# A change to a kernel

A Trainium2 kernel in Tile. Each change is traced through the code before it is run; then its result is given, and at the end why.

## The inputs

The reference program's inputs, by name, type and shape:

~~~text
x: float32 [3125, 256]
src: int32 [103125]
dst: int32 [103125]
L0_gnn_Wq: float32 [256, 256]
L0_gnn_Wk: float32 [256, 256]
L0_gnn_Wv: float32 [256, 256]
L0_gnn_ln_g: float32 [256]
L0_gnn_ln_b: float32 [256]
L0_gnn_W1: float32 [256, 1024]
L0_gnn_b1: float32 [1024]
L0_gnn_alpha: float32 [1024]
L0_gnn_W2: float32 [1024, 256]
L0_gnn_b2: float32 [256]
L0_mix_Wqkv: float32 [768, 256]
L0_mix_bqkv: float32 [768]
L0_mix_Wproj: float32 [256, 256]
L0_mix_bproj: float32 [256]
L0_mix_temperature: float32 [1, 8, 1, 1]
L0_ffn_Wr: float32 [256, 8]
L0_ffn_br: float32 [8]
L0_ffn_ln_g: float32 [8, 256]
L0_ffn_ln_b: float32 [8, 256]
L0_ffn_W1: float32 [8, 256, 1024]
L0_ffn_b1: float32 [8, 1024]
L0_ffn_W2: float32 [8, 1024, 256]
L0_ffn_b2: float32 [8, 256]
~~~

## The kernel

This version passes the check below. Parts that the changes do not touch are left out, as marked.

~~~python
import heapq
import math
from contextlib import ExitStack
import numpy as np
import concourse.bass as bass
import concourse.tile as tile
from concourse import mybir
from concourse._compat import with_exitstack
F32 = mybir.dt.float32
BF16 = mybir.dt.bfloat16
F16 = mybir.dt.float16
I32 = mybir.dt.int32
I16 = mybir.dt.int16
AF = mybir.ActivationFunctionType
OP = mybir.AluOpType
AX = mybir.AxisListType
SP = mybir.EngineType.SP
P = 128
N, F = 3125, 256
NT = 25
NP = NT * P
NL = N - (NT - 1) * P
E = 103125
EC = 806
EP = P * EC
BC, BW = 4, 202
EB = P * BC * BW
SENT = NP
GH, GD = 4, 64
MH, MD = 8, 32
HP = MH // 2
NQ = 17 * MD
RM = 4 * P
NF = RM + 16 + MD + 1
NE, HID = 8, 1024
NM = HID // P
SLOTS = (64, 44, 42, 40, 39, 38, 37, 36, 36, 35, 35, 34, 33, 33, 32, 32, 31, 30, 30, 29, 28, 27, 26, 25, 23)
SM = max(SLOTS)
NB = 65
CH = 8
RING = 4
LC = 4
BIG = 4096
NEG = -3.0e38
MINIT = -1.0e38
MSCALE = float(MD) ** 0.25
SWITCH = 8.0
UNIT, PHI = 4, 3
URGENT = {}
QUEUE = 4.0
BANKS = (2, 2, 2, 2)
P4 = 2
WBUF, HBUF = 4, 8
PRICE = ({"DVE": 1.0, "Pool": 1.0}, {"DVE": 8.0, "ACT": 1.0, "Pool": 5.0}, {"DVE": 3.0, "ACT": 1.0})
WORK, WRT = 17400, 3400
STAGES = ((2, 2),) + ((2,),) * 9 + ((1,),) * 3
CAP = 4096
SPARE = NE * CAP - P
WR = 2 * HID + NM + 4
FX = F + 2
def expert_tiles(stages):
    tiles, n = [], 0
    for s in stages:
        n += 2 * P * sum(s)
        tiles.append(max(0, -(-(n - NE * (P - 1)) // P)) - sum(tiles))
    tiles[-1] = (2 * N + NE * (P - 1)) // P - sum(tiles[:-1])
    return tiles
TILES = expert_tiles(STAGES)
NSTAGE = len(STAGES)
# ... lines 70 to 94 left out
    one = np.zeros((P, 1), np.float32)
# ... lines 96 to 98 left out
ENGINES = ("PE", "DVE", "ACT", "Pool", "SP")
PITCH = {F32: 4, I32: 4, BF16: 2, F16: 2, I16: 2}
LAT = {(e, f): 0.37 if f == "PE" else 0.2 if e == "PE" else 0.08 if (e, f) == ("Pool", "DVE") else 0.14
       for e in ENGINES for f in ENGINES}
class Op:
    def __init__(self, eng, cost, fn, reads, writes, move=0.0, table=None, bank=None):
        self.ways = [[(eng, cost, [fn])]]
        self.reads, self.writes, self.move, self.table, self.bank = reads, writes, move, table, bank
        self.member, self.skip = None, ()
        self.start, self.succ, self.left, self.bias = None, [], 0, 0.0
class Plan:
    def __init__(self, tc):
        self.tc, self.ops, self.part = tc, [], None
    def engine(self, name, real):
        plan = self
        class Noted:
            def __getattr__(self, op):
                return lambda *args, **kw: plan.note(name, op, real, args, kw)
        return Noted()
    @staticmethod
    def span(ap):
        t, size, off = ap.tensor, PITCH[ap.dtype], ap.offset
        dims = [list(d) for d in ap.ap]
        p0, p1 = 0, 1
        if getattr(t, "_space", None) in (bass.MemoryType.SB, bass.MemoryType.PSUM):
            pitch, n = dims[0]
            dims = dims[1:]
            p0, off = divmod(off, pitch)
            p1 = p0 + n
        end = off + sum((n - 1) * abs(s) for s, n in dims) + 1
        return t.name, p0, p1, off * size, end * size
    def note(self, eng, op, real, args, kw):
        outs, ins = [], []
        for i, v in list(enumerate(args)) + list(kw.items()):
            if isinstance(v, bass.IndirectOffsetOnAxis):
                ins.append(v.ap)
            elif isinstance(v, bass.AP):
                (outs if i == "out" or (i == 0 and "out" not in kw) else ins).append(v)
        o = outs[0]
        n = max(math.prod(v.shape[1:]) for v in outs + ins)
        move, table, bank = 0.0, None, None
        if "dma" in op:
            side = o if kw.get("out_offset") is None else kw["in_"]
            move = math.prod(side.shape) * PITCH[side.dtype] / 360e3
            cost = 1.04 if eng == "Pool" else 0.06
# ... lines 144 to 152 left out
        elif eng == "ACT":
# ... lines 154 to 156 left out
            if op == "activation":
                table = {AF.Exp: "exp", AF.Gelu: "gelu"}.get(args[2])
        elif eng == "DVE":
            cost = 0.065 + n * (0.53e-3 if op in ("tensor_copy", "memset") else 1.05e-3)
        else:
            cost = 0.15 + n * (0.165 if kw.get("op") == OP.pow else 0.85e-3 if op == "memset" else 1.66e-3)
        self.add(Op(eng, cost, lambda: getattr(real, op)(*args, **kw), [self.span(v) for v in ins],
                    [self.span(v) for v in outs], move, table, bank))
    def add(self, op):
        op.bias = URGENT.get(self.part, 0.0)
        self.ops.append(op)
    def either(self, price, *ways):
        first = None
        for w in ways:
            k = len(self.ops)
            w()
            ops = self.ops[k:]
            del self.ops[k:]
            if first is None:
                first = ops[0]
                ops[0].ways, way = [], ops[0].ways
                ops[0].steps = way[0]
            steps = []
            for o in ops:
                (eng, cost, fns), = o.ways[0] if o.ways else o.steps
                if steps and steps[-1][0] == eng:
                    steps[-1] = (eng, steps[-1][1] + cost, steps[-1][2] + fns)
                else:
                    steps.append((eng, cost, fns))
                if o is not first:
                    first.reads, first.writes = first.reads + o.reads, first.writes + o.writes
            first.ways.append(steps)
        first.price, first.bank = price, None
        self.ops.append(first)
    def apart(self, member, skip):
        op, tc = self.ops[-1], self.tc
        op.member, op.skip = member, skip
        ((e, cost, (fn,)),), = op.ways
        def issue():
            ins = fn().ins
            for k in skip:
                tc.declare_no_dep(ins, group=k, reason="other rows")
            tc.add_to_no_dep_group(member, ins)
        op.ways = [[(e, cost, [issue])]]
    def depend(self):
        ops = self.ops
        written = {w[0] for o in ops for w in o.writes}
        seen, banks = {}, {}
        for i, o in enumerate(ops):
            before = {}
            for rw, spans in ((0, o.reads), (1, o.writes)):
                for t, p0, p1, a, b in spans:
                    if t not in written:
                        continue
                    keep = []
                    for e in seen.get(t, ()):
                        j, w, q0, q1, c, d, member = e
                        hit = j != i and p0 < q1 and q0 < p1 and a < d and c < b and member not in o.skip
                        if hit and (rw or w):
                            before[j] = before.get(j, True) and bool(rw)
                        if not (rw and hit and p0 <= q0 and q1 <= p1 and a <= c and d <= b):
                            keep.append(e)
                    keep.append((i, rw, p0, p1, a, b, o.member))
                    seen[t] = keep
            if o.bank:
                if o.bank in banks:
                    before.setdefault(banks[o.bank], True)
                banks[o.bank] = i
            o.left = len(before)
            for j, free in before.items():
                ops[j].succ.append((i, free))
        self.level = [0.0] * len(ops)
        for i in range(len(ops) - 1, -1, -1):
            o = ops[i]
            own = min(sum(x[1] for x in w) for w in o.ways) + (o.move + 2.0 if o.move else 0.0)
            self.level[i] = own + max((self.level[j] + self.lat(o, ops[j], o.ways[0][-1][0], free)
                                       for j, free in o.succ), default=0.0)
    @staticmethod
    def lat(o, p, eng, free):
        if len(p.ways) > 1:
            return 0.14
        to = p.ways[0][0][0]
        return 0.0 if eng == to and not o.move and (free or eng == "PE") else LAT[eng, to]
    def order(self):
        ops = self.ops
# ... lines 242 to 247 left out
        def avail(i, step=0):
            if not step:
                ways = ops[i].ways
                chosen[i] = ways[0] if len(ways) == 1 else min(
                    ways, key=lambda w: max(free[w[0][0]] - now, 0.0) + load[w[0][0]]
                    + sum(c * ops[i].price[e] for e, c, _ in w))
            e, cost, _ = chosen[i][step]
            load[e] += cost
            heapq.heappush(ready[e], (prio[i], i, step))
# ... lines 257 to 307 left out
    def issue(self):
        with self.tc.manual_schedule():
            for _, fns in self.order():
                for fn in fns:
                    fn()
class Tiles:
    def __init__(self, pool=None, bufs=1, block=None):
        self.pool, self.bufs, self.block, self.at, self.rings = pool, bufs, block, 0, {}
    def tile(self, shape, dtype, name, bufs=None, room=None):
        w = -(-math.prod((room or shape)[1:]) * PITCH[dtype] // 32) * 8
        if name not in self.rings:
            made = []
            for i in range(bufs or self.bufs):
                if self.block is None:
                    made.append(self.pool.tile([P, w], F32, name=f"{name}_{i}"))
                else:
                    made.append(self.block[:, self.at:self.at + w])
                    self.at += w
            self.rings[name] = (made, [0])
        made, turn = self.rings[name]
        turn[0] += 1
        return shaped(made[(turn[0] - 1) % len(made)], shape, dtype)
class Banks:
    def __init__(self, banks):
        self.banks, self.turn = banks, 0
    def tile(self, shape, dtype, name=None):
        self.turn += 1
        return shaped(self.banks[(self.turn - 1) % len(self.banks)], shape, dtype)
def shaped(v, shape, dtype):
    if dtype != F32:
        v = v.bitcast(dtype)
    v = v[:shape[0], :math.prod(shape[1:])]
    if len(shape) > 2:
        names = "abcde"[:len(shape) - 1]
        v = v.rearrange(f"p ({' '.join(names)}) -> p {' '.join(names)}", **dict(zip(names, shape[1:])))
    return v
@with_exitstack
def gps_layer(ctx, tc, a, out):
    nc = tc.nc
    V, S, G, T = nc.vector, nc.scalar, nc.gpsimd, nc.tensor
    dma = nc.sync.dma_start
    adma = nc.scalar.dma_start
    PS = bass.MemoryType.PSUM
    cst = ctx.enter_context(tc.tile_pool(name="cst", bufs=1))
    dram = ctx.enter_context(tc.tile_pool(name="dram", bufs=1, space=bass.MemoryType.DRAM))
    def rows_to_all(dst_ap, v, n, offset=0):
        dma(dst_ap, bass.AP(tensor=v.tensor, offset=v.offset + offset, ap=[[0, P], [1, n]]))
    kv_tab = dram.tile([NP, 2 * F], F32, name="kv_tab")
    qx_tab = dram.tile([NP, 2 * F], F32, name="qx_tab")
    qn_tab = dram.tile([NP, F], F32, name="qn_tab")
    kd_tab = dram.tile([NP, MH * 48], F32, name="kd_tab")
    v1_tab = dram.tile([NP, MH * 33], F32, name="v1_tab")
    mx_tab = dram.tile([NP, F], F32, name="mx_tab")
    st_tab = dram.tile([NP, 8 + F], F32, name="st_tab")
    csr = dram.tile([EB + 64, 1], I32, name="csr")
    sd = dram.tile([EB, 1], I32, name="sd")
    src_pad = dram.tile([EP, 1], I32, name="src_pad")
    dst_pad = dram.tile([EP, 1], I32, name="dst_pad")
    nxt_tab = dram.tile([NP + P, 1], I32, name="nxt_tab")
    xs_tab = dram.tile([NE * CAP, FX], F32, name="xs_tab")
    acc_tab = dram.tile([N + P, F], F32, name="acc_tab")
    def rows(tab, t, n=1):
        return tab[t * P:(t + n) * P, :].rearrange("(t p) f -> p t f", p=P)
    def by_row(ap):
        return bass.IndirectOffsetOnAxis(ap=ap, axis=0)
    colmp = cst.tile([P, P], I32, name="colmp")
    G.iota(colmp, pattern=[[1, P]], base=0, channel_multiplier=-1)
    iota_i = cst.tile([P, P], I32, name="iota_i")
    G.iota(iota_i, pattern=[[1, P]], base=0, channel_multiplier=0)
    ident = cst.tile([P, P], F32, name="ident")
    V.tensor_scalar(ident, colmp, 0.0, None, op0=OP.is_equal)
    ident_b = cst.tile([P, P], BF16, name="ident_b")
    V.tensor_copy(ident_b, ident)
    iota_f = cst.tile([P, P], F32, name="iota_f")
    V.tensor_copy(iota_f, iota_i)
    before = cst.tile([P, P], BF16, name="before")
    V.tensor_scalar(before, colmp, 0.0, None, op0=OP.is_gt)
    ones = cst.tile([P, P], BF16, name="ones")
    V.memset(ones, 1.0)
    nhalf = cst.tile([P, 16], F32, name="nhalf")
    V.memset(nhalf, -0.5)
    pn = cst.tile([P, NT], I32, name="pn")
    pdeg = cst.tile([P, NT], F32, name="pdeg")
    poff = cst.tile([P, NT], F32, name="poff")
    poff_i = cst.tile([P, NT], I32, name="poff_i")
    slots = cst.tile([P, NT], F32, name="slots")
    nmore = cst.tile([1, 1], I32, name="nmore")
    def stats(pool, xs, name):
        k = len(xs)
        bs, mv, ve, rs = (pool.tile([P, max(k, 2)] + d, F32, name=name + x)[:, :k]
                          for x, d in (("_bs", [6]), ("_mv", [2]), ("_ve", []), ("_rs", [])))
        for i, v in enumerate(xs):
            V.bn_stats(bs[:, i, :], v)
            V.bn_aggr(mv[:, i, :], bs[:, i, :])
        V.tensor_scalar(ve, mv[:, :, 1], 1e-5, None, op0=OP.add)
        G.tensor_tensor(rs, ve, nhalf[:, :k], op=OP.pow)
        return mv, rs
    def normalize(o, v, mv, rs, i):
        V.tensor_scalar(o, v, mv[:, i, 0:1], rs[:, i:i + 1], op0=OP.subtract, op1=OP.mult)
    xp = ExitStack()
    X = xp.enter_context(tc.tile_pool(name="xp", bufs=1)).tile([P, NT, F], F32, name="X")
    dst, src = a["dst"], a["src"]
    nflag = cst.tile([1, 1], I32, name="nflag")
    nsort = cst.tile([1, 1], I32, name="nsort")
    with tc.tile_pool(name="ck", bufs=1) as ck, tc.tile_pool(name="ckp", bufs=1, space=PS) as ckp:
        D = ck.tile([P, EC + 1], I32, name="D")
# ... lines 414 to 417 left out
        pad = ck.tile([1, EB + 64 - E], I32, name="pad")
        V.memset(pad, SENT)
        padz = ck.tile([1, EB + 64 - E], I32, name="padz")
# ... lines 421 to 430 left out
        viol = ck.tile([P, EC], BF16, name="viol")
        V.tensor_tensor(viol, D[:, :EC], D[:, 1:], op=OP.is_gt)
        vmx = ck.tile([P, 1], BF16, name="vmx")
        V.tensor_reduce(vmx, viol, AX.X, OP.max)
        v_ps = ckp.tile([1, 1], F32, name="v_ps")
        T.matmul(v_ps, vmx, ones[:, :1], start=True, stop=True)
        vany = ck.tile([1, 1], F32, name="vany")
# ... lines 438 to 441 left out
    with tc.tile_pool(name="ep", bufs=1) as ep, tc.tile_pool(name="eo", bufs=2) as eo, \
            tc.tile_pool(name="eps", bufs=1, space=PS) as eps:
        with tc.For_i(0, unsorted, 1):
            dma(dst_pad.rearrange("(p e) o -> p (e o)", e=EC), sd[:EP, :].rearrange("(p e) o -> p (e o)", e=EC))
            dma(src_pad.rearrange("(p e) o -> p (e o)", e=EC), csr[:EP, :].rearrange("(p e) o -> p (e o)", e=EC))
            D = ep.tile([P, EC], I32, name="D")
            dma(D, sd[:EP, :].rearrange("(p e) o -> p (e o)", e=EC))
            tmp_i = ep.tile([P, EC], I32, name="tmp_i")
            hi = ep.tile([P, EC], BF16, name="hi")
            lo = ep.tile([P, EC], BF16, name="lo")
            V.tensor_scalar(tmp_i, D, 7, None, op0=OP.arith_shift_right)
            V.tensor_copy(hi, tmp_i)
            tmp_j = ep.tile([P, EC], I32, name="tmp_j")
            V.tensor_scalar(tmp_j, D, P - 1, None, op0=OP.bitwise_and)
            V.tensor_copy(lo, tmp_j)
            iota_b = ep.tile([P, P], BF16, name="iota_b")
            V.tensor_copy(iota_b, iota_f)
            h_ps = eps.tile([P, NT], F32, name="h_ps")
            CB = 31
            for c in range(0, EC, CB):
                oh_lo = eo.tile([P, CB, P], BF16, name="oh_lo")
                oh_hi = eo.tile([P, CB, NT], BF16, name="oh_hi")
# ... lines 464 to 469 left out
            deg = ep.tile([P, NT], F32, name="deg")
            V.tensor_copy(deg, h_ps)
            bef_f = ep.tile([P, P], F32, name="bef_f")
            V.tensor_copy(bef_f, before)
            one_f = ep.tile([P, P], F32, name="one_f")
            V.memset(one_f, 1.0)
            cum_ps = eps.tile([P, NT], F32, name="h_ps")
            T.matmul(cum_ps, bef_f, deg, start=True, stop=True)
            cum = ep.tile([P, NT], F32, name="cum")
            V.tensor_copy(cum, cum_ps)
            tot_ps = eps.tile([P, NT], F32, name="h_ps")
            T.matmul(tot_ps, one_f, deg, start=True, stop=True)
            tot = ep.tile([P, NT], F32, name="tot")
# ... lines 483 to 485 left out
            while s < NT:
                nrun = ep.tile([P, NT], F32, name=f"run{s}")
# ... lines 488 to 491 left out
            off = ep.tile([P, NT], F32, name="off")
            V.tensor_tensor(off, run, tot, op=OP.subtract)
            V.tensor_tensor(off, off, cum, op=OP.add)
            off_i = ep.tile([P, NT], I32, name="off_i")
# ... lines 496 to 498 left out
            ei = ep.tile([1, P], I32, name="ei")
# ... lines 500 to 502 left out
    with tc.tile_pool(name="so", bufs=1) as so:
        with tc.For_i(0, rounds, 1) as i:
            earlier = so.tile([P, P], F32, name="earlier")
            V.tensor_scalar(earlier, colmp, 0.0, None, op0=OP.is_lt)
            dcol = so.tile([P, 1], I32, name="dcol")
            scol = so.tile([P, 1], I32, name="scol")
            drow = so.tile([P, P], I32, name="drow")
# ... lines 510 to 512 left out
            dcf = so.tile([P, 1], F32, name="dcf")
            V.tensor_copy(dcf, dcol)
            drf = so.tile([P, P], F32, name="drf")
            V.tensor_copy(drf, drow)
            eq = so.tile([P, P], F32, name="eq")
            V.tensor_scalar(eq, drf, dcf, None, op0=OP.is_equal)
            cnt = so.tile([P, 1], F32, name="cnt")
            V.tensor_reduce(cnt, eq, AX.X, OP.add)
            eqb = so.tile([P, P], F32, name="eqb")
            V.tensor_tensor(eqb, eq, earlier, op=OP.mult)
            rank = so.tile([P, 1], F32, name="rank")
            V.tensor_reduce(rank, eqb, AX.X, OP.add)
            nx = so.tile([P, 1], I32, name="nx")
            G.indirect_dma_start(out=nx, out_offset=None, in_=nxt_tab[:, :], in_offset=by_row(dcol[:, :1]))
            nxf = so.tile([P, 1], F32, name="nxf")
            V.tensor_copy(nxf, nx)
            pos = so.tile([P, 1], I32, name="pos")
            V.tensor_tensor(pos, nxf, rank, op=OP.add)
            new = so.tile([P, 1], I32, name="new")
            V.tensor_tensor(new, nxf, cnt, op=OP.add)
            more = so.tile([P, 1], F32, name="more")
            V.tensor_scalar(more, rank, 1.0, cnt, op0=OP.add, op1=OP.is_lt)
            V.tensor_scalar(more, more, float(2 * BIG), dcf, op0=OP.mult, op1=OP.add)
            keep = so.tile([P, 1], I32, name="keep")
# ... lines 537 to 541 left out
    with tc.tile_pool(name="ip", bufs=1) as ip, tc.tile_pool(name="aw", bufs=1) as aw, \
            tc.tile_pool(name="at", bufs=2) as at, tc.tile_pool(name="ips", bufs=1, space=PS) as ips, \
            tc.tile_pool(name="aps", bufs=2, space=PS) as aps, tc.tile_pool(name="tps", bufs=2, space=PS) as tps:
        lasts = ip.tile([P, BC], I32, name="lasts")
        with nc.allow_non_contiguous_dma(reason="one word per block"):
            dma(lasts, sd.rearrange("(p c w) o -> p c (w o)", c=BC, w=BW)[:, :, BW - 1])
        lastf = ip.tile([P, BC], F32, name="lastf")
        V.tensor_copy(lastf, lasts)
        node16 = ip.tile([P, NP], I16, name="node16")
        G.iota(node16, pattern=[[1, NP]], base=0, channel_multiplier=0)
        node = ip.tile([P, NT], F32, name="node")
        nodei = ip.tile([P, NT], I32, name="nodei")
        G.iota(nodei, pattern=[[P, NT]], base=0, channel_multiplier=1)
        V.tensor_copy(node, nodei)
        r_ps = ips.tile([P, NT], F32, name="i_ps")
        after = [ip.tile([P, NP], BF16, name=f"after{c}") for c in range(BC)]
# ... lines 558 to 562 left out
        rf = ip.tile([P, NT], F32, name="rf")
        V.tensor_copy(rf, r_ps)
        ri = ip.tile([P, NT], I32, name="ri")
        V.tensor_copy(ri, rf)
        blk = ip.tile([P, NT, BW], I32, name="blk")
# ... lines 568 to 570 left out
        off = ip.tile([P, NT + 1], F32, name="off")
        V.memset(off[:, NT:], float(E))
        cnt = ip.tile([P, NT], F32, name="cnt")
        for b in range(0, NT, 5):
            lt = ip.tile([P, 5, BW], BF16, name="lt", bufs=2)
# ... lines 576 to 578 left out
        up = ip.tile([P, P], F32, name="up")
        V.tensor_scalar(up, colmp, -1.0, None, op0=OP.is_equal)
        wrap = ip.tile([P, P], F32, name="wrap")
        V.tensor_scalar(wrap, colmp, float(P - 1), None, op0=OP.is_equal)
        n_ps = ips.tile([P, NT], F32, name="i_ps")
        T.matmul(n_ps, up, off[:, :NT], start=True, stop=False)
        T.matmul(n_ps, wrap, off[:, 1:], start=False, stop=True)
        deg = ip.tile([P, NT], F32, name="deg")
        V.tensor_tensor(deg, n_ps, off[:, :NT], op=OP.subtract)
        cls = ip.tile([P, NT], F32, name="cls")
# ... lines 589 to 591 left out
        hot = ip.tile([P, NT, NB], BF16, name="hot")
        V.tensor_tensor(hot, cls[:, :, None].to_broadcast([P, NT, NB]),
                        iota_f[:, None, :NB].to_broadcast([P, NT, NB]), op=OP.is_equal)
        c_ps = ips.tile([P, NB], F32, name="i_ps")
        for t in range(NT):
            T.matmul(c_ps, ident_b, hot[:, t, :], start=t == 0, stop=t == NT - 1)
        cb = ip.tile([P, NB], BF16, name="cb")
        V.tensor_copy(cb, c_ps)
        w_ps = ips.tile([P, 2, NB], F32, name="i_ps")
        T.matmul(w_ps[:, 0, :], before, cb, start=True, stop=True)
        T.matmul(w_ps[:, 1, :], ones, cb, start=True, stop=True)
        wt2 = ip.tile([P, 2, NB], F32, name="wt2")
        V.tensor_copy(wt2, w_ps)
        zero = ip.tile([P, NB], F32, name="zero")
        V.memset(zero, 0.0)
        basec = ip.tile([P, NB], F32, name="basec")
# ... lines 608 to 610 left out
        sel = ip.tile([P, NT, NB], F32, name="sel")
        V.tensor_tensor(sel, hot, basec[:, None, :].to_broadcast([P, NT, NB]), op=OP.mult)
        rank = ip.tile([P, NT], F32, name="rank")
        V.tensor_reduce(rank, sel, AX.X, OP.add)
        tri = ip.tile([P, NT, NT], F32, name="tri")
        V.tensor_tensor(tri, iota_f[:, None, :NT].to_broadcast([P, NT, NT]),
                        iota_f[:, :NT, None].to_broadcast([P, NT, NT]), op=OP.is_lt)
        same = ip.tile([P, NT, NT], F32, name="same")
        V.tensor_tensor(same, cls[:, :, None].to_broadcast([P, NT, NT]),
                        cls[:, None, :].to_broadcast([P, NT, NT]), op=OP.is_equal)
        V.tensor_tensor(same, same, tri, op=OP.mult)
        wit = ip.tile([P, NT], F32, name="wit")
        V.tensor_reduce(wit, same, AX.X, OP.add)
        rki = ip.tile([P, NT], I32, name="rki")
        V.tensor_tensor(rki, rank, wit, op=OP.add)
        def bits(v, shift, mask, name):
            o = ip.tile([P, NT], I32, name=name)
            V.tensor_scalar(o, v, shift, mask, op0=OP.arith_shift_right, op1=OP.bitwise_and)
            f = ip.tile([P, NT], F32, name=name + "f")
            V.tensor_copy(f, o)
            return f
        offi = ip.tile([P, NT], I32, name="offi")
        V.tensor_copy(offi, off[:, :NT])
        degi = ip.tile([P, NT], I32, name="degi")
# ... lines 635 to 638 left out
        hot_l = ip.tile([P, NT, P], F16, name="hot_l")
        V.tensor_tensor(hot_l, rl[:, :, None].to_broadcast([P, NT, P]),
                        iota_f[:, None, :].to_broadcast([P, NT, P]), op=OP.is_equal)
        hot_h = ip.tile([P, NT, NT], F32, name="hot_h")
        V.tensor_tensor(hot_h, rh[:, :, None].to_broadcast([P, NT, NT]),
                        iota_f[:, None, :NT].to_broadcast([P, NT, NT]), op=OP.is_equal)
        pay = ip.tile([P, NT, 6, NT], F16, name="pay")
        for j, v in enumerate(parts):
            V.tensor_tensor(pay[:, :, j, :], hot_h, v[:, :, None].to_broadcast([P, NT, NT]), op=OP.mult)
        p_ps = ips.tile([P, 6, NT], F32, name="i_ps")
# ... lines 649 to 651 left out
        got = ip.tile([P, 6, NT], F32, name="got")
# ... lines 653 to 658 left out
        ex = ip.tile([P, NT], F32, name="ex")
        V.tensor_tensor(ex, pdeg, slots, op=OP.subtract)
        exm = ip.tile([P, 1], F32, name="exm")
        V.tensor_reduce(exm, ex, AX.X, OP.max)
        ex_ps = ips.tile([1, P], F32, name="i_ps")
        T.transpose(ex_ps, exm, ident)
        exa = ip.tile([1, 1], F32, name="exa")
        V.tensor_reduce(exa, ex_ps, AX.X, OP.max)
        V.tensor_scalar(exa, exa, float(LC - 1), 0.0, op0=OP.add, op1=OP.max)
        exi = ip.tile([1, 1], I32, name="exi")
        V.tensor_copy(exi, exa)
        V.tensor_scalar(nmore, exi, LC.bit_length() - 1, None, op0=OP.arith_shift_right)
        wall = aw.tile([P, 2, 3 * F], F32, name="wall")
        for i, w in enumerate(("gnn_Wk", "gnn_Wv", "gnn_Wq")):
            dma(wall[:, :, i * F:(i + 1) * F], a[w].rearrange("(k p) f -> p k f", p=P))
        wmix = aw.tile([P, 2, 3 * F], F32, name="wmix")
        dma(wmix, a["mix_WqkvT"].rearrange("(k p) f -> p k f", p=P))
        bq = aw.tile([P, 2 * F], F32, name="bq")
        rows_to_all(bq, a["mix_bqkv"], 2 * F)
        cfac = aw.tile([P, 2 * MH], F32, name="cfac")
# ... lines 679 to 681 left out
        v1s = [aw.tile([P, MH, 33], F32, name=f"v1{i}") for i in range(3)]
        for v in v1s:
            G.memset(v[:, :, 0:1], 1.0)
        z = aw.tile([P, FX], F32, name="z")
# ... lines 686 to 689 left out
        for g in range(5):
# ... lines 691 to 695 left out
            qk = at.tile([P, 5, 2 * F], F32, name="qk")
            ss = at.tile([P, 5, 2 * MH], F32, name="ss")
            for i, t in enumerate(ts):
                qx = at.tile([P, 1, 2 * F], F32, name="qx", bufs=3)
                normalize(qx[:, 0, F:], X[:, t, :], mv, rs, i)
                xt_ps = tps.tile([P, 2, P], F32, name="xt_ps")
                for k in range(2):
                    T.transpose(xt_ps[:, k, :], qx[:, 0, F + k * P:F + (k + 1) * P], ident)
                xt = at.tile([P, 2, P], F32, name="xt", bufs=3)
                S.copy(xt, xt_ps)
                kv_ps = aps.tile([P, 2 * F], F32, name="kv_ps")
                qv_ps = aps.tile([P, 2 * F], F32, name="qv_ps", bufs=1)
                qk_ps = aps.tile([P, 2 * F], F32, name="qk_ps")
# ... lines 709 to 712 left out
                kv = at.tile([P, 1, 2 * F], F32, name="kv")
# ... lines 714 to 721 left out
                sq = at.tile([P, 2 * F], F32, name="sq")
# ... lines 723 to 728 left out
            yi = at.tile([P, n], I32, name="yi")
# ... lines 730 to 732 left out
            for it in range(3):
                u = at.tile([P, n], F32, name="nu")
                V.scalar_tensor_tensor(u, y, -0.5, y, op0=OP.mult, op1=OP.mult)
                V.tensor_tensor(u, u, sf, op=OP.mult)
                o = at.tile([P, n], F32, name=f"ny{it}")
# ... lines 738 to 741 left out
            for i, t in enumerate(ts):
                qn = at.tile([P, MH, MD], F32, name="qn")
                kd = at.tile([P, MH, 48], F32, name="kd")
# ... lines 745 to 750 left out
        st0 = aw.tile([P, 8 + F], F32, name="st0")
# ... lines 752 to 755 left out
    def attend(pool, kv, n, q, mneg, lg, mn, l, acc, multiply, weigh, total):
        for c0 in range(0, n, UNIT):
            c1 = min(c0 + UNIT, n)
            prod = pool.tile([P, UNIT, F], F32, name="prod", bufs=2)[:, :c1 - c0]
# ... lines 760 to 765 left out
        pe = pool.tile([P, CH + 1, GH], F32, name="pe")
# ... lines 767 to 774 left out
    def multiply(o, v, w):
        V.tensor_tensor(o, v, w, op=OP.mult)
    def weigh(o, v, w):
        V.tensor_tensor(o, v, w[:, :, None].to_broadcast([P, GH, GD]), op=OP.mult)
    def total(o, v, V=V):
        V.tensor_reduce(o, v.rearrange("p c f -> p f c"), AX.X, OP.add)
    more_rounds = nc.values_load(nmore[0:1, 0:1], min_val=0, max_val=E // LC + 1)
    with tc.tile_pool(name="mo", bufs=2) as mo, tc.tile_pool(name="mc", bufs=1) as mc:
        base = mc.tile([P, 1], F32, name="base")
        V.memset(base, 0.0)
        with tc.For_i(0, more_rounds, 1):
            for t in range(NT):
                slot = mo.tile([P, LC], F32, name="slot")
                V.tensor_scalar(slot, iota_f[:, :LC], base, float(SLOTS[t]), op0=OP.add, op1=OP.add)
                ok = mo.tile([P, LC], F32, name="ok")
                V.tensor_scalar(ok, slot, pdeg[:, t:t + 1], None, op0=OP.is_lt)
                V.tensor_scalar(slot, slot, poff[:, t:t + 1], None, op0=OP.add)
                pos = mo.tile([P, LC], I32, name="mpos")
                V.tensor_tensor(pos, slot, ok, op=OP.mult)
                nb = mo.tile([P, LC], I32, name="nb")
# ... lines 795 to 797 left out
                kv = mo.tile([P, LC + 1, 2 * F], F32, name="mkv")
# ... lines 799 to 801 left out
                mneg = mo.tile([P, LC], F32, name="mmneg")
                V.tensor_scalar(mneg, ok, 1.0, -NEG, op0=OP.subtract, op1=OP.mult)
                q = mo.tile([P, 2 * F], F32, name="mq")
                G.indirect_dma_start(out=q, out_offset=None, in_=qx_tab[:, :], in_offset=by_row(pn[:, t:t + 1]))
                st = mo.tile([P, 8 + F], F32, name="mst")
                dma(st, st_tab[t * P:(t + 1) * P, :])
                lg = mo.tile([P, CH + 1, GH], F32, name="mlg")
# ... lines 809 to 812 left out
    plan = Plan(tc)
    V, S, G, T = (plan.engine(*x) for x in (("DVE", nc.vector), ("ACT", nc.scalar), ("Pool", nc.gpsimd),
                                            ("PE", nc.tensor)))
    dma = plan.engine("SP", nc.sync).dma_start
    fw = ctx.enter_context(tc.tile_pool(name="fw", bufs=1))
    gt = Tiles(fw, 2)
    ht = Tiles(fw, NM)
    work = fw.tile([P, WORK], F32, name="work")
    ps = ctx.enter_context(tc.tile_pool(name="ps", bufs=1, space=PS))
    banks = [ps.tile([P, 512], F32, name=f"bank{i}") for i in range(8)]
# ... lines 823 to 826 left out
    idx = fw.tile([P, sum(SLOTS)], I32, name="idx")
    first = [sum(SLOTS[:t]) for t in range(NT)]
    edges = bass.AP(tensor=csr.tensor, offset=csr.offset, ap=[[SM, EB // SM], [1, SM]])
    def sources(t):
        n = SLOTS[t]
        win = gt.tile([P, SM], I32, name="win")
        G.indirect_dma_start(out=win, out_offset=None, in_=edges,
                             in_offset=bass.IndirectOffsetOnAxis(ap=poff_i[:, t:t + 1], axis=1))
        inv = gt.tile([P, SM], F32, name="inv")
        V.tensor_scalar(inv[:, :n], iota_f[:, :n], pdeg[:, t:t + 1], None, op0=OP.is_ge)
        V.scalar_tensor_tensor(idx[:, first[t]:first[t] + n], inv[:, :n], float(BIG), win[:, :n], op0=OP.mult, op1=OP.add)
    gam = fw.tile([P, F], F32, name="gam")
    rows_to_all(gam, a["gnn_ln_g"], F)
    w1g = fw.tile([P, 2, HID], F32, name="w1g")
    dma(w1g, a["gnn_W1"].rearrange("(k p) f -> p k f", p=P))
    w2g = fw.tile([P, NM, F], F32, name="w2g")
    dma(w2g, a["gnn_W2"].rearrange("(m p) f -> p m f", p=P))
    b1g = fw.tile([P, NM], F32, name="b1g")
    Ag = fw.tile([P, 2, F], F32, name="Ag")
    cg = fw.tile([P, F], F32, name="cg")
    if True:
        pw = Tiles(block=work)
        alg = pw.tile([P, NM], F32, name="alg")
        gcol = pw.tile([P, 2], F32, name="gcol")
        bcol = pw.tile([P, 2], F32, name="bcol")
        with nc.allow_non_contiguous_dma(reason="small vectors over partitions"):
# ... lines 853 to 857 left out
        b2g = pw.tile([P, F], F32, name="b2g")
        rows_to_all(b2g, a["gnn_b2"], F)
        V.tensor_tensor(cg, cg, b2g, op=OP.add)
        w1T = pw.tile([P, NM, F], F32, name="w1T")
        w2a = pw.tile([P, NM, F], F32, name="w2a")
        for m in range(NM):
            ps = psA.tile([P, 512], F32, name="psA")
# ... lines 865 to 869 left out
        b_ps = psO.tile([P, NM], F32, name="psO")
# ... lines 871 to 874 left out
        for c in range(2):
            ps = psA.tile([P, 512], F32, name="psA")
# ... lines 877 to 882 left out
        bb = pw.tile([P, NM, P], F32, name="bb")
        V.tensor_copy(bb, b1g[:, :, None].to_broadcast([P, NM, P]))
        ps = psA.tile([P, 512], F32, name="psA")
# ... lines 886 to 888 left out
    wr = fw.tile([P, 2, NE], F32, name="wr")
    with nc.allow_non_contiguous_dma(reason="small vectors over partitions"):
        dma(wr, a["ffn_Wr"].rearrange("(k p) e -> p k e", p=P))
    b2e = fw.tile([NE, F], F32, name="b2e")
    dma(b2e, a["ffn_b2"])
    br = fw.tile([P, NE], F32, name="br")
    rows_to_all(br, a["ffn_br"], NE)
    order = fw.tile([P, NE], F32, name="order")
    V.tensor_scalar(order, iota_f[:, :NE], -1.0, float(NE), op0=OP.mult, op1=OP.add)
    live = fw.tile([P, NT], F32, name="live")
    V.memset(live, 1.0)
    livei = fw.tile([P, 1], I32, name="livei")
    G.iota(livei, pattern=[[1, 1]], base=0, channel_multiplier=1)
    V.tensor_scalar(live[:, NT - 1:], livei, float(NL), None, op0=OP.is_lt)
    ring = [fw.tile([P, CH + 1, 2 * F], F32, name=f"kv{i}") for i in range(RING)]
    for i, r in enumerate(ring):
        (V if i == 0 else G).memset(r, 0.0)
    ecap = fw.tile([P, NE], F32, name="ecap")
    V.tensor_scalar(ecap, iota_f[:, :NE], float(CAP), None, op0=OP.mult)
    upto = fw.tile([P, NE], F32, name="upto")
    V.tensor_copy(upto, ecap)
    done = fw.tile([P, NE], F32, name="done")
    V.memset(done, 0.0)
    zero = fw.tile([P, NE], F32, name="zero")
    V.memset(zero, 0.0)
    offs = fw.tile([P, NE + 1], F32, name="offs")
    V.memset(offs[:, NE:], float(2 * NE * CAP))
    def any_multiply(o, v, w):
        plan.either(PRICE[0], lambda: V.tensor_tensor(o, v, w, op=OP.mult),
                    lambda: G.tensor_tensor(o, v, w, op=OP.mult))
    def any_weigh(o, v, w):
        ww = w[:, :, None].to_broadcast([P, GH, GD])
        plan.either(PRICE[1], lambda: V.tensor_tensor(o, v, ww, op=OP.mult),
                    lambda: G.tensor_tensor(o, v, ww, op=OP.mult),
                    lambda: [S.activation(o[:, h], v[:, h], AF.Copy, scale=w[:, h:h + 1]) for h in range(GH)])
    def any_copy(o, v):
        plan.either(PRICE[2], lambda: V.tensor_copy(o, v), lambda: S.copy(o, v))
    def any_scale(o, v, w):
        plan.either(PRICE[2], lambda: V.tensor_scalar(o, v, w, None, op0=OP.mult),
                    lambda: S.activation(o, v, AF.Copy, scale=w))
    def any_total(o, v):
        total(o, v, V)
    def transposed(pool, xs, name, pst):
        k = len(xs)
        o = pool.tile([P, 2, 2 * P], F32, name=name)
        ps = pst.tile([P, 2, 2 * P], F32, name="psT")
        for c in range(2):
            for i, v in enumerate(xs):
                T.transpose(ps[:, c, i * P:(i + 1) * P], v[:, c * P:(c + 1) * P], ident)
        S.copy(o[:, :, :k * P], ps[:, :, :k * P])
        return o
    m1 = Tiles(block=work)
    Fm = [m1.tile([P, 5, P], F32, name=f"Fm{h}") for h in range(HP)]
    def mixer_sum():
        if True:
            m3 = Tiles(block=work[:, m1.at:])
            corr = m3.tile([P, 5, P], F32, name="corr")
            dma(corr, a["c_corr"])
            crem = m3.tile([64, 64], F32, name="crem")
            dma(crem, a["c_rem"])
            phis = [m3.tile([P, 2, NF], F32, name=f"phi{i}") for i in range(PHI)]
# ... lines 950 to 952 left out
            for hp in range(HP):
                kd = m3.tile([P, NT, 96], F32, name="kd3", bufs=2)
                v1 = m3.tile([P, NT, 66], F32, name="v13", bufs=1)
                dma(kd, kd_tab[:, hp * 96:(hp + 1) * 96].rearrange("(t p) f -> p t f", p=P))
                dma(v1, v1_tab[:, hp * 66:(hp + 1) * 66].rearrange("(t p) f -> p t f", p=P))
                ps = [psM.tile([P, 512], F32, name="psM") for b in range(2)]
# ... lines 959 to 975 left out
                S_ = m3.tile([P, RM + 64], F32, name="S_")
# ... lines 977 to 979 left out
                r_ps = psU.tile([P, 4, P], F32, name="psT")
                for k in range(4):
                    T.transpose(r_ps[:, k, :], S_[:, k * P:(k + 1) * P], ident)
                R0 = m3.tile([P, P], F32, name="R0")
                S.activation(R0, r_ps[:, 0, :], AF.Copy, scale=0.5 / N)
                S.activation(Fm[hp][:, 1:4, :], r_ps[:, 1:, :], AF.Copy, scale=0.5 / N)
                rr_ps = psU.tile([64, P], F32, name="psT")
                T.transpose(rr_ps, S_[:, RM:], ident)
                Rr = m3.tile([64, P], F32, name="Rr")
                S.copy(Rr, rr_ps)
                f_ps = psU.tile([P, P], F32, name="psT")
# ... lines 991 to 995 left out
                q_ps = psU.tile([P, P], F32, name="psT")
# ... lines 997 to 1001 left out
    def mixer_apply():
        if True:
            m4 = Tiles(block=work[:, m1.at:])
            self_ = m4.tile([P, 4, F], F32, name="q4").rearrange("p t f -> p (t f)")[:96, :RM + 64]
            dma(self_, a["c_sel"])
            selb = m4.tile([96, RM + 64], BF16, name="selb")
            V.tensor_copy(selb, self_)
            one = m4.tile([P, 1], F32, name="one")
            dma(one, a["c_one"])
            wp = m4.tile([P, 2, F], F32, name="wp")
            dma(wp, a["mix_WprojT"].rearrange("(k p) f -> p k f", p=P))
            bp = m4.tile([P, F], F32, name="bp")
            rows_to_all(bp, a["mix_bproj"], F)
            bl = m4.tile([P, F], F32, name="bl")
            rows_to_all(bl, a["gnn_ln_b"], F)
            V.tensor_tensor(bp, bp, bl, op=OP.add)
            bv = m4.tile([P, 2], F32, name="bv")
            with nc.allow_non_contiguous_dma(reason="a small vector over partitions"):
                dma(bv, bass.AP(tensor=a["mix_bqkv"].tensor, offset=a["mix_bqkv"].offset + 2 * F, ap=[[1, P], [P, 2]]))
            bvb = m4.tile([P, 2, P], F32, name="bvb")
            V.tensor_copy(bvb, bv[:, :, None].to_broadcast([P, 2, P]))
            b_ps = psY.tile([P, 512], F32, name="psY")[:, :F]
# ... lines 1024 to 1026 left out
            for t0 in range(0, NT, 4):
                k = min(4, NT - t0)
                n = k * P
                q = m4.tile([P, 4, F], F32, name="q4")
                dma(q[:, :k], rows(qn_tab, t0, k))
                xb = m4.tile([P, 4, F], F32, name="xb")
# ... lines 1033 to 1040 left out
                qs = m4.tile([P, 4, MH, 3, MD], BF16, name="qs")
# ... lines 1042 to 1049 left out
                qT = m4.tile([96, MH, 512], BF16, name="qT")
                for h in range(MH):
                    t_ps = psU.tile([96, 512], BF16, name="psT")
# ... lines 1053 to 1056 left out
                ym = m4.tile([P, 4, MH, MD], F32, name="ym")
                for hp in range(HP):
                    y_ps = psY.tile([P, 512], F32, name="psY")
                    for c in range(5):
                        p = m4.tile([P, 2, 512], F32, name="ph4", bufs=P4)
                        if c == 4:
                            s_ps = psM.tile([P, 512], F32, name="psM")
# ... lines 1064 to 1067 left out
                        else:
                            for h in range(2):
                                s_ps = psM.tile([P, 512], F32, name="psM")
# ... lines 1071 to 1076 left out
                    yT = m4.tile([P, 512], F32, name="yT", bufs=2)
                    S.copy(yT[:, :n], y_ps[:, :n])
                    yt_ps = psU.tile([P, 4, P], F32, name="psT")
# ... lines 1080 to 1082 left out
                    ry = m4.tile([P, 4, 2], F32, name="ry")
# ... lines 1084 to 1087 left out
                for t in range(k):
                    yT2 = transposed(m4, [ym[:, t].rearrange("p h d -> p (h d)")], "yT2", psU)
                    po = psY.tile([P, 512], F32, name="psY")[:, :F]
# ... lines 1091 to 1094 left out
                yield
    def mixer():
        yield from mixer_sum()
        yield from mixer_apply()
    nring = [0]
    def attention(t, rst):
        qx = gt.tile([P, 2 * F], F32, name="gq")
        G.indirect_dma_start(out=qx, out_offset=None, in_=qx_tab[:, :], in_offset=by_row(pn[:, t:t + 1]))
        st = gt.tile([P, 8 + F], F32, name="gst")
        dma(st, st_tab[t * P:(t + 1) * P, :])
        mneg = gt.tile([P, SM], F32, name="mneg")
        V.tensor_scalar(mneg, iota_f[:, :SM], pdeg[:, t:t + 1], NEG, op0=OP.is_ge, op1=OP.mult)
        lg = gt.tile([P, CH + 1, GH], F32, name="lg")
# ... lines 1108 to 1111 left out
        for n, nn in zip(parts, parts[1:]):
# ... lines 1113 to 1118 left out
            nlg = gt.tile([P, CH + 1, GH], F32, name="lg")
# ... lines 1120 to 1122 left out
        rl = gt.tile([P, GH], F32, name="rl")
# ... lines 1124 to 1128 left out
    def gnn_ffn(t0, k, rst):
        n = k * P
        r1 = gt.tile([P, 2, F], F32, name="r1")
# ... lines 1132 to 1136 left out
        for m in range(NM):
            ps = psA.tile([P, 512], F32, name="psA")
            for c in range(2):
                T.matmul(ps[:, :n], w1g[:, c, m * P:(m + 1) * P], rT[:, c, :n], start=c == 0, stop=c == 1)
            hp = ht.tile([P, 2 * P], F32, name="h")
            S.activation(hp[:, :n], ps[:, :n], AF.Relu, bias=b1g[:, m:m + 1])
            hs.append(hp)
        for i in range(k):
            po = psO.tile([P, F], F32, name="psO")
# ... lines 1146 to 1155 left out
    def route(s, t0, k, x2):
        xf = rt.tile([P, 2, F], F32, name="xf")
        mx = rt.tile([P, 2, F], F32, name="mx")
# ... lines 1159 to 1166 left out
        lg_ps = psV.tile([P, 2, NE], F32, name="psO")
# ... lines 1168 to 1171 left out
        def tl(name, shape=(P, 2, NE), dtype=F32):
            return rt.tile(list(shape), dtype, name=name)
# ... lines 1174 to 1176 left out
        one, two = hot[:, 0, :k], hot[:, 1, :k]
        xe = tl("xe", (P, 2, 2, FX))
        def wide(v):
            return v[:, :k, None].to_broadcast(be)
# ... lines 1181 to 1187 left out
        def first_best(v, best, o):
            V.tensor_reduce(best[:, :k], v[:, :k], AX.X, OP.max)
            V.tensor_tensor(cand[:, :k], v[:, :k], wide(best), op=OP.is_equal)
            V.tensor_tensor(cand[:, :k], cand[:, :k], order[:, None, :].to_broadcast(be), op=OP.mult)
            V.tensor_reduce(mxx[:, :k], cand[:, :k], AX.X, OP.max)
            V.tensor_tensor(o, cand[:, :k], wide(mxx), op=OP.is_equal)
# ... lines 1194 to 1200 left out
        c_ps = psV.tile([P, 3, NE], F32, name="psO")
# ... lines 1202 to 1229 left out
        slots = [f"slots{i}" for i in range(NSTAGE)]
# ... lines 1231 to 1240 left out
        wt_ps = psU.tile([NE, 2 * P], F32, name="psT")
        for i in range(k):
            T.transpose(wt_ps[:, i * P:(i + 1) * P], wboth[:, i, :], ident)
        wT = rt.tile([NE, 2 * P], F32, name="wT")
        S.copy(wT[:, :k * P], wt_ps[:, :k * P])
        bases = [f"bases{i}" for i in range(NSTAGE)]
        for i in range(k):
            po = psV.tile([P, F], F32, name="psO")
# ... lines 1249 to 1253 left out
    def full_tiles(n, last):
        def tl(name, shape=(P, NE), dtype=F32, room=None):
            return rt.tile(list(shape), dtype, name=name, room=room)
# ... lines 1257 to 1275 left out
        rowi, ei = (we.tile([P, n], I32, name=x, room=(P, most)) for x in ("rowi", "ei"))
# ... lines 1277 to 1283 left out
    def expert_tile(s, i, rowi, ei):
        last = s == NSTAGE - 1
        pu, pe, pv = (psU2, psE2, psV2) if last else (psU, psE, psV)
        if last:
            w = ring[i % len(ring)].rearrange("p c f -> p (c f)")
            w1, w2 = w[:, :WR], w[:, WR:WR + 2 * HID]
        else:
            w1, w2 = (we.tile([P, n], F32, name="w", bufs=WBUF, room=[P, WR]) for n in (WR, 2 * HID))
        def from_row(v, most, fn):
            return fn(nc.values_load(v[0:1, i:i + 1], engines=[SP], min_val=0, max_val=most))
        for w, v in ((w1, a["ffn_W1x"]), (w2, a["ffn_W2"].rearrange("e (p m) f -> (e p) (m f)", m=NM))):
            plan.add(Op("SP", 0.2, lambda w=w, v=v: from_row(
                ei, NE - 1, lambda e: nc.sync.dma_start(w, v[bass.ds(e * P, P), :])),
                [plan.span(ei[0:1, i:i + 1])], [plan.span(w)], 2.9))
        xs = we.tile([P, FX], F32, name="xs")
        plan.add(Op("SP", 0.2, lambda: from_row(
            rowi, SPARE, lambda r: nc.sync.dma_start(xs, xs_tab[bass.ds(r, P), :])),
            [plan.span(rowi[0:1, i:i + 1]), plan.span(xs_tab[:, :])], [plan.span(xs)], 0.37))
        plan.apart("taken", [f"slots{j}" for j in range(s + 1, NSTAGE)])
        vec = w1[:, 2 * HID:]
        w1 = w1[:, :2 * HID].rearrange("p (k h) -> p k h", k=2)
        w2 = w2.rearrange("p (m f) -> p m f", m=NM)
        ps = pu.tile([P, 2, P], F32, name="psT")
        for c in range(2):
            T.transpose(ps[:, c, :], xs[:, :F].rearrange("p (f k) -> p k f", k=2)[:, c, :], ident)
        xe = we.tile([P, 2, P], F32, name="xeT")
        for c in range(2):
# ... lines 1311 to 1314 left out
        for m in range(NM):
            h_ps = pe.tile([P, P], F32, name="psE")
            for c in range(2):
                T.matmul(h_ps, w1m[:, c, m, :], xe[:, c, :], start=c == 0, stop=c == 1)
            h = we.tile([P, P], F32, name="he", bufs=HBUF)
            S.activation(h, h_ps, AF.Gelu, bias=vec[:, m:m + 1])
            hs.append(h)
        y = we.tile([P, F], F32, name="y")
        po = pv.tile([P, F], F32, name="psO")
        for m in range(NM):
            T.matmul(po, hs[m], w2[:, m, :], start=m == 0, stop=m == NM - 1)
        any_scale(y, po, xs[:, F:F + 1])
        G.indirect_dma_start(out=acc_tab[:, :], out_offset=by_row(xs[:, F + 1:].bitcast(I32)), in_=y, in_offset=None,
                             bounds_check=N + P - 1, oob_is_err=True, compute_op=OP.add)
        plan.apart("added", [f"bases{j}" for j in range(s + 1, NSTAGE)])
    for t in reversed(range(NT)):
        sources(t)
    plan.part = "mixer"
    for _ in mixer():
        pass
    rt = Tiles(block=work[:, :WRT])
    we = Tiles(block=work[:, WRT:], bufs=2)
    def experts(s, rowi, ei):
        for i in range(TILES[s]):
            plan.part = f"experts{s}"
            expert_tile(s, i, rowi, ei)
            yield
    waiting = iter(())
    at = NT - 1
    for s, pairs in enumerate(STAGES):
        for n, k in enumerate(pairs):
            at = at - k if at else NT - 1
            rst = gt.tile([P, 2, F], F32, name="rst")
            plan.part = f"attention{s}"
            for i in range(k):
                attention(at + i, rst[:, i, :])
            plan.part = f"ffn{s}"
            route(s, at, k, gnn_ffn(at, k, rst))
            for _ in range(-(-TILES[s - 1] // len(pairs)) if s else 0):
                next(waiting, None)
        for _ in waiting:
            pass
        plan.part = f"ffn{s}"
        if TILES[s]:
            waiting = experts(s, *full_tiles(TILES[s], s == NSTAGE - 1))
    for _ in waiting:
        pass
    dma(out.rearrange("(p r) f -> p (r f)", p=125), acc_tab[:N, :].rearrange("(p r) f -> p (r f)", p=125))
    with nc.allow_non_contiguous_dma(reason="small vectors over partitions"):
        plan.issue()
_INS = ["x", "src", "dst"] + ["L0_gnn_" + k for k in (
# ... lines 1366 to 1368 left out
def kernel(**inputs):
# ... lines 1370 to 1381 left out
    for k in _INS + list(cs):
        v = np.ascontiguousarray(arrays[k])
        given["in_" + k] = v
        args[k.replace("L0_", "")] = nc.dram_tensor("in_" + k, v.shape, mybir.dt.from_np(v.dtype),
                                                    kind="ExternalInput").ap()
    out = nc.dram_tensor("out_0", (N, F), F32, kind="ExternalOutput").ap()
# ... lines 1388 to 1392 left out
~~~

## The check

Each version is built for the chip and then run in the instruction-level simulator with its race detector on. The run must end, and the outputs must be finite and agree with the reference within bounds. A version can fail by a data race, a semaphore race, a deadlock, NaN or inf, wrong values, a read of memory that it has not written, or a refusal by the build. The simulator fills memory that was never written with NaN and refuses most reads of bytes that still belong to an earlier tile. Tile gives a tile its slot at its first write; tiles of one tag take their slots in the order in which the code first writes them, while other ready work may be reordered; a deadlock over slots is found when the kernel is built.

## Change 1, to the kernel above

~~~diff
--- before.py
+++ after.py
@@ -48,9 +48,10 @@
 UNIT, PHI = 4, 3
 URGENT = {}
 QUEUE = 4.0
+YBUF = 3
 BANKS = (2, 2, 2, 2)
 P4 = 2
-WBUF, HBUF = 4, 8
+WBUF, HBUF, XBUF = 4, 8, 4
 PRICE = ({"DVE": 1.0, "Pool": 1.0}, {"DVE": 8.0, "ACT": 1.0, "Pool": 5.0}, {"DVE": 3.0, "ACT": 1.0})
 WORK, WRT = 17400, 3400
 STAGES = ((2, 2),) + ((2,),) * 9 + ((1,),) * 3
@@ -1295,7 +1296,7 @@
             plan.add(Op("SP", 0.2, lambda w=w, v=v: from_row(
                 ei, NE - 1, lambda e: nc.sync.dma_start(w, v[bass.ds(e * P, P), :])),
                 [plan.span(ei[0:1, i:i + 1])], [plan.span(w)], 2.9))
-        xs = we.tile([P, FX], F32, name="xs")
+        xs = we.tile([P, FX], F32, name="xs", bufs=XBUF)
         plan.add(Op("SP", 0.2, lambda: from_row(
             rowi, SPARE, lambda r: nc.sync.dma_start(xs, xs_tab[bass.ds(r, P), :])),
             [plan.span(rowi[0:1, i:i + 1]), plan.span(xs_tab[:, :])], [plan.span(xs)], 0.37))
@@ -1319,7 +1320,7 @@
             h = we.tile([P, P], F32, name="he", bufs=HBUF)
             S.activation(h, h_ps, AF.Gelu, bias=vec[:, m:m + 1])
             hs.append(h)
-        y = we.tile([P, F], F32, name="y")
+        y = we.tile([P, F], F32, name="y", bufs=YBUF)
         po = pv.tile([P, F], F32, name="psO")
         for m in range(NM):
             T.matmul(po, hs[m], w2[:, m, :], start=m == 0, stop=m == NM - 1)
~~~

### Trace

1. The hunks, in order.
- Hunk 1: adds `YBUF = 3` and `XBUF = 4`; `WBUF, HBUF` stay 4, 8.
- Hunk 2: ring "xs" of `we`, shape [P, FX], goes from the default 2 buffers to 4.
- Hunk 3: ring "y" of `we`, shape [P, F], goes from 2 buffers to 3.
No PSUM bank, semaphore, pool tag or instruction is touched.

2. Where the rings live. `we = Tiles(block=work[:, WRT:], bufs=2)`, and `work = fw.tile([P, WORK], F32)`. The block holds 17400 − 3400 = 14000 fp32 words per partition. `WORK` is unchanged, so the SBUF total stays the same. A ring is cut on first use by `made.append(self.block[:, self.at:self.at + w])` and `self.at += w`, with no bound test in `Tiles`. Question: do the longer rings still end at or below word 14000?

3. Width of each ring, from `w = ceil(prod(room or shape)[1:] * PITCH / 32) * 8`.
- "w": `room=[P, WR]`, WR = 2·1024 + 8 + 4 = 2060; 8240 B / 32 = 257.5, so 258·8 = 2064 words; ×4 = 8256.
- "xs": FX = 258; 1032 / 32 = 32.25, so 33·8 = 264 words.
- "xeT": [P, 2, P] = 256 words; ×2 = 512.
- "he": 128 words ×8 = 1024.
- "y": 256 words.
- "rowi", "ei": `room=(P, most)`; `most` is set in left-out lines of `full_tiles`.

4. Size of `most`. `expert_tiles`, with NE·(P−1) = 1016: n = 1024 gives ceil(8/128) = 1; n = 1536 gives ceil(520/128) = 5, so 4; each further (2,) stage adds 4, reaching 37 after stage 9; stages 10 and 11 add 2 each, reaching 41; the last is (6250 + 1016)//128 − 41 = 56 − 41 = 15. With room for 15 entries, each buffer is 60 B, rounded to 16 words; two names × 2 buffers = 64 words.

5. Offsets in order of first use. TILES[0] = 1, so stage 0 is not `last` and cuts the "w" ring.
- rowi, ei: 0 to 64
- w: 64 to 8320
- xs ×4: 8320 to 9376 (before: 8848)
- xeT: 9376 to 9888
- he: 9888 to 10912
- y ×3: 10912 to 11680 (before: total 10896)
Growth is 2·264 + 256 = 784 words = 3136 B. The end is 46720 B of 56000 B, leaving 9280 B. Lines 1311 to 1314 and the body of `full_tiles` are left out; the printed lines show no other ring on `we`. Even a `most` of 128 would add only 448 words. The printed rings fit.

6. Shifted addresses. xeT and he move up by 528 words; y moves with them. Do they now land on bytes of another user? `rt` ends at `work[:, :WRT]`, below the block. The mixer's `m1`, `m3`, `m4` alias `work` and are noted earlier. `Plan.depend` keys on `t, p0, p1, a, b` byte spans of the tensor, so new overlaps with mixer bytes yield edges automatically, and `plan.issue()` emits under `manual_schedule` on the one tile `work`, where Tile tracks the accesses. All offsets are multiples of 8 words, so fp32 alignment holds.

7. Rotation of "xs". Expert tile j, counted over all 56, gets `made[j % 4]`: j = 0, 1, 2, 3 use buffers 0 to 3, j = 4 returns to 0, j = 30 uses 2, j = 55 uses 3. Each call writes the whole [P, FX] by `dma_start(xs, xs_tab[bass.ds(r, P), :])` before the transposes, `xs[:, F:F + 1]` and `xs[:, F + 1:].bitcast(I32)` read it. Buffers 2 and 3 are thus written at j = 2 and 3 before any read; the 6 padding words are never read. The scatter's index read is noted through `ins.append(v.ap)`, so the refill at j + 4 follows it.

8. Do the no-dependency groups drop an edge that the shorter ring used to supply? The load joins "taken" and skips `slots{j}` for j > s; the scatter joins "added" and skips `bases{j}`. Neither skips its own group. The longer rings remove only write-after-read edges on xs and y between tiles two apart.

9. Accumulating scatters. The Trainium skill, "DMA: Bandwidth & Descriptors", warns that two accumulating DMAs over the same bytes lose additions unless one waits for the other. A node's two expert rows can sit in different tiles. Each scatter writes `acc_tab[:, :]`, its span is the whole table, and `member not in o.skip` is true for "added", so scatter j+1 keeps its write-after-write edge on scatter j. Adjacent tiles already used different y buffers, so the ring never supplied this order.

10. Rotation of "y". j = 0, 1, 2 use 0, 1, 2; j = 3 uses 0; j = 30 uses 0; j = 55 uses 1. `any_scale(y, po, ...)` fills all 256 words before the scatter reads `in_=y`. Values do not depend on the buffer index.

11. Deadlock. The rings are slices of one tile, so no slot is waited for; edges in `depend` point from earlier to later ops.

12. Weighing. No fault follows from the printed lines. The riskiest access is the third y buffer at the end of the block, closed by 11680 ≤ 14000 from `WORK, WRT = 17400, 3400`. The remaining doubt is any ring cut in left-out lines. The version is expected to pass.

Verdict before the run: it passes the check (chance of passing: 88 in 100).

### Result

The version failed with a data race.

~~~text
RaceCondition: Single-core race (core 0)
READ(acc_tab_73) without proper synchronization with prior op WRITE(acc_tab_73) that updates DMASW1_49 to 2576, but this READ only waited on DMASW1_49 >= 2560. Both are SDMA packets (numbered per (queue, engine) ring, over the whole run, in the order their producers registered them): prior is packet #1052 on SWDGE queue 0 (qPoolDynamic) engine 7; current is packet #1059 on SWDGE queue 0 (qPoolDynamic) engine 1: different SDMA engines of one queue, and nothing but a waited semaphore orders packets across engines. Remedy: wait the earlier DMA's semaphore before issuing the later one, or keep eve [cut]
Prior Instruction I-18076 :  PL DMACopy wait:S[DMASW1_49]>=2560 out=[dt.float32@acc_tab_73_set:[[256, 3253], [1, 256]]] in=[dt.float32@work_4306_set+14568:[[17400, 128], [1, 256]], dt.int32@work_4306_set+12769:[[17400, 128], [1, 1]], R[Pool_val_3252_18074]] queue=qPoolDynamic mode=Copy oob_is_err=True cce_op=AluOpType.add single_packet=False ant_dge_precooked=False  update:S[DMASW1_49]+=16
Current Instruction I-18357 :  PL DMACopy wait:S[DVE_49]>=3882 out=[dt.float32@acc_tab_73_set:[[256, 3253], [1, 256]]] in=[dt.float32@work_4306_set+14312:[[17400, 128], [1, 256]], dt.int32@work_4306_set+12241:[[17400, 128], [1, 1]], R[Pool_val_3252_18355]] queue=qPoolDynamic mode=Copy oob_is_err=True cce_op=AluOpType.add single_packet=False ant_dge_precooked=False  update:S[DMASW0_49]+=16
~~~

## Trying a fix

The accumulating scatters I-18076 and I-18357 touch common bytes of `acc_tab`, and the second knows only `DMASW1_49 >= 2560`, not the 2576 that the first posts. Offsets 14568 and 12769 are y buffer 1 and xs buffer 3, so tile j is 7 modulo 12; 14312 and 12241 are y buffer 0 and xs buffer 1, so 9. That is two tiles apart, likely across a stage boundary. With two y buffers `any_scale` of tile j+2 waited for scatter j; `YBUF = 3` removed that wait. The whole-table edge trusted in step 9 is missing, likely because a base store from left-out lines stands between scatters and is excluded by `plan.apart`. A repair must chain each scatter to the previous one through bytes outside those groups; a one-buffer index tile does so and keeps both longer rings.

~~~diff
--- before.py
+++ after.py
@@ -1326,5 +1326,7 @@
             T.matmul(po, hs[m], w2[:, m, :], start=m == 0, stop=m == NM - 1)
         any_scale(y, po, xs[:, F:F + 1])
-        G.indirect_dma_start(out=acc_tab[:, :], out_offset=by_row(xs[:, F + 1:].bitcast(I32)), in_=y, in_offset=None,
+        turn = we.tile([P, 1], I32, name="turn", bufs=1)
+        V.tensor_copy(turn, xs[:, F + 1:].bitcast(I32))
+        G.indirect_dma_start(out=acc_tab[:, :], out_offset=by_row(turn), in_=y, in_offset=None,
                              bounds_check=N + P - 1, oob_is_err=True, compute_op=OP.add)
         plan.apart("added", [f"bases{j}" for j in range(s + 1, NSTAGE)])
~~~

The copy into `turn` must wait until the previous scatter has completed its read of `turn`, and a DMA's completion count also means that its additions have landed. The next scatter waits for that copy, so all scatters form one chain. The ring adds 8 words, ending near 11688 of 14000, and row numbers below 3253 survive the copy exactly. The remaining risk is a missing order between base stores and scatters, in left-out lines, which the new schedule could expose. Chance of passing: 84 in 100.

The patched version passed the check.

The run confirms a chain through `turn` that cures the race under this check; the patched version was not run on a chip. Scatters can no longer overlap; both longer rings stay. Residues modulo 12 also allow a distance of 14, but the refill waits left at distances 3 and 4 would order such a pair, so the two tiles are two apart. `XBUF = 4` had removed a second wait, the xs refill's. The base store was a guess at left-out lines, and why Tile made no wait between the scatters is not shown by the printed ones. "A repair must chain each scatter to the previous one" is too strict: by the printed lines, either ring put back to two buffers would also restore the wait between tiles two apart. Orders of `slots` with loads and `bases` with scatters, which pass the same groups, were not tested alone.

## Why change 1 failed

The Trainium skill, "DMA: Bandwidth & Descriptors", gives the rule: only a waited completion semaphore makes sure that a later DMA reads what an earlier one wrote, and overlapping accumulates can lose additions, so a chip could lose them too where two tiles hold rows of one node. Before the change, tiles j and j+2 shared both their xs and y buffers, and either refill waited for scatter j to complete. `Plan.depend` fixes issue order only.

The trace in hindsight. Step 9 went wrong: "scatter j+1 keeps its write-after-write edge on scatter j". That edge lives in `Plan.depend` and feeds `order()`, and `issue` merely calls `fn()` in that order. It was taken for a completion wait. The instruction actually issued passes through `declare_no_dep` and `add_to_no_dep_group`, so a wait from Tile was assumed, not shown.

"The ring never supplied this order" was tested for adjacent tiles only. Step 8 had already found the lost edges "between tiles two apart" but called them "only write-after-read edges". The last reader there is scatter j itself, so the reuse of each buffer was a wait for its completion. Joining steps 8 and 9 would have exposed the risk.

The offsets in step 5 hold. Step 12 ranked space as the riskiest item, which it was not. The patched version adds a ring to the same block and passes.

To carry over. When a ring that feeds an accumulating DMA is lengthened, list the completion waits that buffer reuse supplied. For each distance now left open at which two scatters can touch the same bytes, find a real semaphore dependency between the scatters, since an edge in an issue-order planner is not one.
